# A change to a kernel

A Trainium2 kernel in raw Bass. Each change is traced through the code before it is run; then its result is given, and at the end why.

## The inputs

From the reference program:

~~~python
kernel_name = 'mk_sandwich_d1_jaxref_r4_3895c6'
_drawn_inputs = setup_inputs
def setup_inputs(seed: int=0):
    np.random.seed(seed)
    _w = jnp.asarray
    def _L0_attn_setup():
        import jax, jax.numpy as jnp
        import numpy as np
        import math
        B, S, D = (4, 512, 256)
        H = 16
        HD = D // H
        DL = 64
        LAMBDA_DECAY = 0.01
        key = jax.random.key(seed)
        ks = jax.random.split(key, 8)
        sc = lambda fan_in: 1.0 / math.sqrt(fan_in)
        return {'x': jax.random.normal(ks[0], (B, S, D), dtype=jnp.float32), 'W_q': jax.random.normal(ks[1], (D, D), dtype=jnp.float32) * sc(D), 'W_k': jax.random.normal(ks[2], (D, D), dtype=jnp.float32) * sc(D), 'W_v': jax.random.normal(ks[3], (D, D), dtype=jnp.float32) * sc(D), 'W_o': jax.random.normal(ks[4], (D, D), dtype=jnp.float32) * sc(D), 'W_down_kv': jax.random.normal(ks[5], (D, DL), dtype=jnp.float32) * sc(D), 'W_up_k': jax.random.normal(ks[6], (DL, D), dtype=jnp.float32) * sc(DL), 'W_up_v': jax.random.normal(ks[7], (DL, D), dtype=jnp.float32) * sc(DL)}
    _L0_attn_in = _L0_attn_setup()
    def _L0_ffn_setup():
        import jax, jax.numpy as jnp
        import numpy as np
        HIDDEN = 256
        N_ROUTED = 16
        N_SHARED = 2
        TOP_K = 2
        MID_R = HIDDEN // 4
        MID_S = HIDDEN // 2
        key = jax.random.key(seed)
        ks = jax.random.split(key, 8)
        s = 0.02
        return {'x': jax.random.normal(ks[0], (2, 256, HIDDEN), dtype=jnp.float32), 'router_w': jax.random.normal(ks[1], (HIDDEN, N_ROUTED), dtype=jnp.float32) * s, 'wg_r': jax.random.normal(ks[2], (N_ROUTED, HIDDEN, MID_R), dtype=jnp.float32) * s, 'wu_r': jax.random.normal(ks[3], (N_ROUTED, HIDDEN, MID_R), dtype=jnp.float32) * s, 'wd_r': jax.random.normal(ks[4], (N_ROUTED, MID_R, HIDDEN), dtype=jnp.float32) * s, 'wg_s': jax.random.normal(ks[5], (N_SHARED, HIDDEN, MID_S), dtype=jnp.float32) * s, 'wu_s': jax.random.normal(ks[6], (N_SHARED, HIDDEN, MID_S), dtype=jnp.float32) * s, 'wd_s': jax.random.normal(ks[7], (N_SHARED, MID_S, HIDDEN), dtype=jnp.float32) * s}
    _L0_ffn_in = _L0_ffn_setup()
    _d = {'L0_attn_x': _L0_attn_in['x'], 'L0_attn_W_q': _L0_attn_in['W_q'], 'L0_attn_W_k': _L0_attn_in['W_k'], 'L0_attn_W_v': _L0_attn_in['W_v'], 'L0_attn_W_o': _L0_attn_in['W_o'], 'L0_attn_W_down_kv': _L0_attn_in['W_down_kv'], 'L0_attn_W_up_k': _L0_attn_in['W_up_k'], 'L0_attn_W_up_v': _L0_attn_in['W_up_v'], 'L0_ffn_router_w': _L0_ffn_in['router_w'], 'L0_ffn_wg_r': _L0_ffn_in['wg_r'], 'L0_ffn_wu_r': _L0_ffn_in['wu_r'], 'L0_ffn_wd_r': _L0_ffn_in['wd_r'], 'L0_ffn_wg_s': _L0_ffn_in['wg_s'], 'L0_ffn_wu_s': _L0_ffn_in['wu_s'], 'L0_ffn_wd_s': _L0_ffn_in['wd_s']}
    _x0 = _d['L0_attn_x']
    _d['L0_attn_x'] = jax.random.normal(jax.random.fold_in(jax.random.key(seed), 1), (2, 2048, 256), dtype=_x0.dtype)
    del _x0
    return _d
def setup_inputs(seed=0):
    import zlib
    import numpy as np
    out = dict(_drawn_inputs(seed))
    spreads = {}
    factors = {}
    for name, (base, spread) in spreads.items():
        noise = np.random.default_rng([zlib.crc32(name.encode()), seed]).standard_normal(out[name].shape)
        drawn = base * np.exp(spread * noise) if base else spread * noise
        out[name] = jnp.asarray(drawn.astype(out[name].dtype))
    for name, factor in factors.items():
        out[name] = (out[name] * factor).astype(out[name].dtype)
    return out
~~~

## The kernel

This version passes the check below. Parts that the changes do not touch are left out, as marked.

~~~python
import numpy as np
import concourse.bass as bass
from concourse import mybir
from contextlib import ExitStack
F32 = mybir.dt.float32
U32 = mybir.dt.uint32
I32 = mybir.dt.int32
BF16 = mybir.dt.bfloat16
ALU = mybir.AluOpType
ACT = mybir.ActivationFunctionType
AX = mybir.AxisListType
P = 128
B, S, D = 2, 2048, 256
T = B * S
H, HD = 16, 16
LAT = 64
DECAY = 0.01
KD = D // P
STRIP = 32
KT = S // P
CH = 512
QC = S // CH
CT = CH // P
NB = T // CH
NE, MR = 16, 64
NSH, MS = 2, 128
HT = (NSH * MS + NE * MR) // P
EPT = P // MR
LN_EPS = 1e-5
TOP_EPS = 1e-9
SAFE = 60.0
PRIME = 2
def emit(nc, io):
    ctx = ExitStack()
    with ctx:
        sb = lambda n, s, d=F32: ctx.enter_context(nc.sbuf_tensor(n, s, d))
        sem = lambda n: ctx.enter_context(nc.semaphore(n))
        ident = sb("ident", [P, P])
        small = sb("small", [P, 1152])
        xT = sb("xT", [P, KD, T])
        V_all = sb("V_all", [P, B * H, KT, HD])
        decay = sb("decay", [P, 2, S])
        w_qk = sb("w_qk", [P, 2, KD, D])
        w_unit = sb("w_unit", [P, 2, KD, P])
        stack = sb("stack", [P, 2, 4, S], BF16)
        part = sb("part", [P, 2, 2, 3, CH], BF16)
        work = sb("work", [P, 13312])
        ps = ctx.enter_context(nc.psum_tensor("ps", [P, 8, CH], F32))
        dram = lambda n, s: nc.dram_tensor(n, s, F32, kind="Internal").ap()
        attn_dram = dram("attn_dram", [T, D])
        parts_dram = nc.dram_tensor("parts_dram", [4, 3, B * H, HD, S], BF16, kind="Internal").ap()
# ... lines 52 to 58 left out
def carve(t, at, *shape):
    n = int(np.prod(shape))
    v = t[:, at:at + n]
    names = "abcd"[:len(shape)]
    if len(shape) > 1:
        v = v.rearrange(f"p ({' '.join(names)}) -> p {' '.join(names)}", **{k: s for k, s in zip(names[1:], shape[1:])})
    return v
def prologue(nc, io, sem, ident, xT, V_all, decay, small, w_qk, work, ps, **_):
# ... lines 67 to 77 left out
    xn = carve(work, 8192, 2, CT, D)
    bn = carve(small, 0, NB, CT, 6)
    mv = carve(small, 192, NB, CT, 2)
    ve = carve(small, 256, NB, CT)
    rs = carve(small, 288, NB, CT)
    mhalf = carve(small, 320, CT)
    ident_in, w_in, dec_in = sem("ident_in"), sem("w_in"), sem("dec_in")
    dec_ones = sem("dec_ones")
    x_in = [sem(f"x_in{i}") for i in range(4)]
    kv_sum, kvT_ps, kvT_sb = sem("kv_sum"), sem("kvT_ps"), sem("kvT_sb")
    cT_ps, cT_sb, eff_ps, eff_sb = sem("cT_ps"), sem("cT_sb"), sem("eff_ps"), sem("eff_sb")
    stats, aggr, var_eps, rstd, xn_ready = sem("stats"), sem("aggr"), sem("var_eps"), sem("rstd"), sem("xn_ready")
    half_set, xT_ps, xT_sb, v_ps, v_sb = sem("half_set"), sem("xT_ps"), sem("xT_sb"), sem("v_ps"), sem("v_sb")
    x_dram = io["L0_attn_x"].rearrange("b s d -> (b s) d").rearrange("(n j p) d -> n p j d", j=CT, p=P)
    rows = lambda w: w.rearrange("(k p) n -> p k n", p=P)
    with nc.Block() as block:
        @block.sync
        def _(sp):
# ... lines 96 to 110 left out
        def _(pool):
# ... lines 112 to 117 left out
        def _(dve):
# ... lines 119 to 148 left out
        def _(pe):
# ... lines 150 to 164 left out
            for n in range(NB):
# ... lines 166 to 175 left out
                for j in range(CT):
                    if j % 2 == 0 and n >= 1:
                        pe.wait_ge(v_sb, 2 * (n - 1) + j // 2 + 1)
                    for k in range(KD):
                        at = (n * CT + j) * P
# ... lines 181 to 185 left out
        def _(act):
# ... lines 187 to 200 left out
def attention(nc, io, sb, sem, ident, xT, V_all, decay, small, w_qk, w_unit, stack, part, work, ps, attn_dram, parts_dram, **_):
# ... lines 202 to 206 left out
    split = carve(work, 12288, 2, CH)
# ... lines 208 to 225 left out
    s_ = {n: sem("a_" + n) for n in names}
    s_.update(att_out=sem("a_att_out"), stk0=sem("a_stk0"), stk1=sem("a_stk1"), out0=sem("a_out0"), out1=sem("a_out1"))
    cst_in, vg_set, stack_set, mneg_set = sem("cst_in"), sem("vg_set"), sem("stack_set"), sem("mneg_set")
    wait = lambda eng, name, v: eng.wait_ge(s_[name], v + PRIME)
    prime = lambda eng, *ns: [eng.sem_inc(s_[n], PRIME) for n in ns]
# ... lines 231 to 234 left out
    PPU = P // HD // 2
    ROWS = 6 * HD
# ... lines 237 to 274 left out
    with nc.Block() as block:
        @block.sync
        def _(sp):
            sp.dma_start(dmask, io["c_diag"][0]).then_inc(cst_in, 16)
            sp.dma_start(dmaskT, io["c_diag"][1]).then_inc(cst_in, 16)
            def load_stack(m, par):
                for kind in range(4):
                    for row, pt in enumerate((0, 0, 0, 1, 1, 2) if kind in (QL, QU) else (0, 1, 2, 0, 1, 0)):
                        src = parts_dram[kind, pt, bass.ds(m, 1)].rearrange("o d s -> (o d) s")
                        sp.dma_start(stack[row * HD:(row + 1) * HD, par, kind, :], src).then_inc(s_[f"stk{par}"], 16)
            def store_parts(unit, c, which, k):
                wait(sp, "prep_sb", k + 1)
                for a in range(2):
                    kind = 2 * which + a
                    dst = parts_dram[kind].rearrange("i h d s -> i (h d) s")
                    dst = dst[:, bass.ds(unit * P, P), bass.ds(c * CH, CH)].rearrange("i r s -> r i s")
                    sp.dma_start(dst, part[:, which, a]).then_inc(s_[f"out{which}"], 16)
            def store_att(it):
                wait(sp, "att_sb", 2 * it + 2)
                dst = attn_dram.rearrange("(b t p) (u d) -> b u p t d", b=B, p=P, d=2 * HD)
                sp.dma_start(dst[bass.ds(it // (H // 2), 1), bass.ds(it % (H // 2), 1)].rearrange("b u p t d -> p (b u t) d"), att).then_inc(s_["att_out"], 16)
            def shift_rows(m, par):
                wait(sp, "mx_link", 4 * (m + 1))
                for q in (QL, QU):
                    for i in range(3):
                        dst = stack[ROWS + i:ROWS + i + 1, par, q, :].rearrange("a (t p) -> a t p", p=P)
# ... lines 301 to 330 left out
        def _(pool):
# ... lines 332 to 346 left out
            def place_diagonal(n, par, kt):
# ... lines 348 to 350 left out
                at = slice(kt * P, (kt + 1) * P)
# ... lines 352 to 370 left out
        def _(dve):
            prime(dve, *"proj_free prep_link prep_sb o_sb rden_sb att_sb d_sb mx_mul mx_red mx_all mx_neg mx_link mx_part z_add bd bd_link flag".split())
            def prepare(c, which, k, bank):
                at = slice(c * CH, (c + 1) * CH) if isinstance(c, int) else bass.ds(c * CH, CH)
# ... lines 375 to 390 left out
            def set_flag(slot):
# ... lines 392 to 394 left out
                at = flags[:, slot:slot + 1] if isinstance(slot, int) else flags[:, bass.ds(slot, 1)]
                nc.vector.tensor_scalar(at, bound_new[:, 0:1], SAFE, None, ALU.is_gt).then_inc(s_["flag"], 1)
            def normalise(m, par):
# ... lines 398 to 405 left out
                dst = att[:, :, par * HD:(par + 1) * HD].rearrange("p (c j) d -> p j c d", c=QC)
# ... lines 407 to 416 left out
            def maxima(m, par, bank):
# ... lines 418 to 428 left out
                nc.vector.tensor_scalar(mneg[:, 0:KT], mneg[:, 0:KT], -1.0, None, ALU.mult).then_inc(s_["mx_neg"], 1)
# ... lines 430 to 437 left out
                nc.vector.tensor_tensor(mleft[0:KT], mrow[0:KT], mrow3[0:KT, 0], ALU.subtract).then_inc(s_["mx_link"], 1)
# ... lines 439 to 441 left out
                nc.vector.tensor_tensor(mrow3[0:KT, 2], mleft[0:KT], mrow3[0:KT, 1], ALU.subtract).then_inc(s_["mx_link"], 1)
                for c in range(QC):
                    wait(dve, "z_ps", m * QC + c + 1)
                    nc.vector.tensor_tensor(diag_s[:, par, chunk(c)], diag_s[:, par, chunk(c)], ps[:, bank], ALU.add).then_inc(s_["z_add"], 1)
            for par in range(2):
                nc.vector.memset(stack[ROWS:P, par, QL:QU + 1, :], 0.0).then_inc(stack_set, 1)
                nc.vector.memset(stack[ROWS:P, par, KL:KU + 1, :], 1.0).then_inc(stack_set, 1)
# ... lines 449 to 456 left out
            dve.sem_inc(s_["bd"], 1)
# ... lines 458 to 461 left out
            def pair(it, prep, first, last):
                for par in range(2):
# ... lines 464 to 470 left out
                    if par == 0:
                        wait(dve, "prep_sb", 2 * QC + 2 * it + 2 if prep else 2 * QC + 2 * (NPAIR - PPU))
                        dve.sem_inc(s_["bd"], 1)
# ... lines 474 to 481 left out
        def _(pe):
            prime(pe, *"proj_ps sc_ps pv_done oT_ps d_ps mx_ps mxT_ps z_ps".split())
            def project(at, which, bank):
                for k in range(KD):
                    m = nc.tensor.matmul(ps[:, bank], w_unit[:, which, k], xT[:, k, at:at + CH] if isinstance(at, int) else xT[:, k, bass.ds(at, CH)],
                                         start=k == 0, stop=k == KD - 1)
                m.then_inc(s_["proj_ps"], 1)
# ... lines 489 to 507 left out
            def diagonal(m, par, c, bank):
                for j in range(CT):
                    at = (c * CT + j) * P
# ... lines 511 to 513 left out
            def maxima(m, par, bank):
# ... lines 515 to 526 left out
                nc.tensor.transpose(ps[:, bank, 0:P], mneg, ident[:, :]).then_inc(s_["mxT_ps"], 1)
                wait(pe, "mx_link", 4 * m + 1)
                wait(pe, "mx_rows", (m + 1) * (6 * 16))
                for c in range(QC):
                    if c:
                        wait(pe, "z_add", m * QC + c)
                    nc.tensor.matmul(ps[:, bank], stack[ROWS:ROWS + 3, par, KL, 0:P], stack[ROWS:ROWS + 3, par, QL, chunk(c)],
                                     start=True, stop=True).then_inc(s_["z_ps"], 1)
            wait(pe, "w", 1)
            for k in range(2 * QC):
                if k:
                    wait(pe, "proj_free", k)
                project(k // 2 * CH, k % 2, ACC + 1)
# ... lines 540 to 549 left out
            def pair(it, prep, first, last):
                for par in range(2):
                    n = it * 2 + par
                    idle = ACC + 1 - par
                    end = last and par
                    wait(pe, "vg", n + 1)
                    for s in range(NSTEP):
# ... lines 557 to 559 left out
                        elif not (first and par == 0):
                            products(1 - par, n - 1, NSTEP - 2 + s)
                        scores(par, n, s, 1)
                        if s == 2 and not (first and par == 0):
                            transposes(n - 1, 1 - par)
                        if par == 0 and prep:
                            at = ((it // PPU + 1) // KD) * S + (it % PPU) * CH
                            if s == 5:
                                wait(pe, "w", it + 2)
                                if not first:
                                    wait(pe, "att_sb", n)
                                project(at, 0, idle)
                            if s == 8:
                                wait(pe, "proj_free", 2 * QC + 2 * it + 1)
                                project(at, 1, idle)
                        if s >= NSTEP - QC - 1 and s < NSTEP - 1 and not end:
# ... lines 576 to 578 left out
                            else:
# ... lines 580 to 582 left out
                                elif not (first and par == 0):
# ... lines 584 to 587 left out
                        guarded(pe, it + par, lambda: maxima(n + 1, 1 - par, idle), counts)
            pairs(pe, pair)
            for s in (NSTEP - 2, NSTEP - 1):
                products(1, B * H - 1, s)
            transposes(B * H - 1, 1)
        @block.scalar
        def _(act):
            prime(act, "exp_done", "dexp")
            def pair(it, prep, first, last):
                for par in range(2):
                    n = it * 2 + par
                    wait(act, "d_sb", (n + 1) * QC)
                    wait(act, "z_add", (n + 1) * QC)
                    nc.scalar.activation(diag_s[:, par], diag_s[:, par], ACT.Exp, scale=SCALE).then_inc(s_["dexp"], 1)
                    for s in range(NSTEP):
                        for half in range(2):
                            wait(act, "sc_ps", n * NHALF + 2 * s + half + 1)
                            if half == 0:
                                wait(act, "pv_done", buffer_used(par, n, s))
                            src = ps[:, half_of(s, half):half_of(s, half) + 2].rearrange("p a b -> p (a b)")
                            a, z = half * HALF, (half + 1) * HALF
                            own = s * P
                            parts = [(a, z)] if not a <= own < z else [x for x in ((a, own), (own + P, z)) if x[0] < x[1]]
                            for lo, hi in parts:
# ... lines 612 to 842 stand in the diff
    NR = HT - NSH
    def loop(eng, body):
        with eng.Fori(0, NB // 2) as i:
            for par in range(2):
                body(i * 2 + par, par, i)
# ... lines 848 to 854 stand in the diff
            loop(sp, body)
            for par in range(2):
                sp.wait_ge(out_done[par], 16 * NB // 2 + PRIME)
        @block.gpsimd
        def _(pool):
            for par in range(2):
                pool.sem_inc(out_done[par], PRIME)
            nc.gpsimd.memset(mhalf, -0.5).then_inc(half3, 1)
            pool.wait_ge(half3, 1)
            def body(n, par, i):
                pool.wait_ge(fve, n + 1)
                nc.gpsimd.tensor_tensor(rs, ve, mhalf, ALU.pow).then_inc(frs, 1)
            loop(pool, body)
        @block.scalar
        def _(act):
            act.sem_inc(gate_sb, PRIME)
            def body(n, par, i):
                for h in range(HT):
                    act.wait_ge(g_ps, n * HT + h + 1)
                    if h >= 2:
                        act.wait_ge(hu_sb, n * HT + h - 1 + PRIME)
                    else:
                        act.wait_ge(hu_sb, n * HT + PRIME)
                    nc.scalar.activation(gate[:, h % 2], ps[:, h % 2], ACT.Silu).then_inc(gate_sb, 1)
            loop(act, body)
# ... lines 880 to 886 stand in the diff
                    if h >= 2:
                        pe.wait_ge(gate_sb, n * HT + h - 1 + PRIME)
                    else:
                        pe.wait_ge(gate_sb, n * HT + PRIME)
                    for k in range(KD):
                        m = nc.tensor.matmul(ps[:, h % 2], w_up[:, 0, k, h], x(k), start=k == 0, stop=k == KD - 1)
                    m.then_inc(g_ps, 1)
                    if h >= 2:
                        pe.wait_ge(hu_sb, n * HT + h - 1 + PRIME)
                    else:
                        pe.wait_ge(hu_sb, n * HT + PRIME)
                    if h >= NSH:
                        pe.wait_ge(h_sb, n * NR + max(h - NSH - 1, 0) + PRIME)
                    for k in range(KD):
                        m = nc.tensor.matmul(ps[:, 2 + h % 2], w_up[:, 1, k, h], x(k), start=k == 0, stop=k == KD - 1)
                    m.then_inc(u_ps, 1)
                    if h >= NSH:
                        e = h - NSH
                        nc.tensor.matmul(ps[:, 4 + h % 2], sel[:, e], combT[:, bass.ds(n * CH, CH)], start=True, stop=True).then_inc(c_ps, 1)
                pe.wait_ge(h_sb, (n + 1) * NR + PRIME)
                pe.wait_ge(hu_sb, (n + 1) * HT + PRIME)
                pe.wait_ge(fzn, n + PRIME)
                for j in range(CT):
                    for h in range(HT):
                        m = nc.tensor.matmul(ps[:, 6 + j // 2, (j % 2) * D:(j % 2 + 1) * D], hid[:, par, h, j * P:(j + 1) * P], w_dn[:, h],
                                             start=h == 0, stop=h == HT - 1)
                m.then_inc(dn_ps, 1)
            loop(pe, body)
        @block.vector
        def _(dve):
            for own in (hu_sb, h_sb, fzn):
                dve.sem_inc(own, PRIME)
            def body(n, par, i):
                dve.wait_ge(dn_ps, n + PRIME)
                for h in range(HT):
                    dve.wait_ge(u_ps, n * HT + h + 1)
                    dve.wait_ge(gate_sb, n * HT + h + 1 + PRIME)
                    nc.vector.tensor_tensor(hid[:, par, h], gate[:, h % 2], ps[:, 2 + h % 2], ALU.mult).then_inc(hu_sb, 1)
                    if h >= NSH:
                        dve.wait_ge(c_ps, n * NR + h - NSH + 1)
                        dve.wait_ge(hu_sb, n * HT + h + 1 + PRIME)
                        nc.vector.tensor_tensor(hid[:, par, h], hid[:, par, h], ps[:, 4 + h % 2], ALU.mult).then_inc(h_sb, 1)
                y = lambda j: ps[:, 6 + j // 2, (j % 2) * D:(j % 2 + 1) * D]
                dve.wait_ge(dn_ps, n + 1 + PRIME)
                for j in range(CT):
                    i_ = nc.vector.bn_stats(bn[:, j], y(j))
                i_.then_inc(fchain, 1)
                dve.wait_ge(fchain, n * 2 + 1)
                nc.vector.memset(ve, LN_EPS)
                for j in range(CT):
                    i_ = nc.vector.bn_aggr(mv[:, j], bn[:, j])
                i_.then_inc(fchain, 1)
                dve.wait_ge(fchain, n * 2 + 2)
                nc.vector.tensor_tensor(ve, ve, mv[:, :, 1], ALU.add).then_inc(fve, 1)
                dve.wait_ge(frs, n + 1)
                for j in range(CT):
                    i_ = nc.vector.tensor_scalar(zn[:, j], y(j), mv[:, j, 0:1], rs[:, j:j + 1], ALU.subtract, ALU.mult)
                i_.then_inc(fzn, 1)
                dve.wait_ge(fzn, n + 1 + PRIME)
                dve.wait_ge(out_done[par], i * 16 + PRIME)
                nc.vector.tensor_tensor(res[:, par], zn, x1[:, bass.ds(n * CT, CT), :], ALU.add).then_inc(fres, 1)
            loop(dve, body)
_INS = ["L0_attn_x", "L0_attn_W_q", "L0_attn_W_k", "L0_attn_W_v", "L0_attn_W_o", "L0_attn_W_down_kv", "L0_attn_W_up_k",
        "L0_attn_W_up_v", "L0_ffn_router_w", "L0_ffn_wg_r", "L0_ffn_wu_r", "L0_ffn_wd_r", "L0_ffn_wg_s", "L0_ffn_wu_s",
        "L0_ffn_wd_s"]
def constants():
    t = np.arange(S, dtype=np.float64) - S // 2
    decay = np.exp(np.array([-DECAY, DECAY])[:, None, None] * np.broadcast_to(t, (STRIP, S)))
    s, q = np.arange(P)[:, None], np.arange(P)[None, :]
    diag = np.where(s > q, np.exp(-2 * DECAY * (s - q)), 1.0)
# ... lines 957 to 963 stand in the diff
    import numpy as _np
    import concourse.bacc as _bacc
    from concourse import mybir as _mybir
    from concourse.bass_utils import run_bass_kernel_spmd as _run
    nc = _bacc.Bacc("TRN2", target_bir_lowering=False, num_devices=1)
    arrays, io = {}, {}
    for name, a in [(n, _np.ascontiguousarray(inputs[n])) for n in _INS] + list(constants().items()):
        arrays[f"in_{name}"] = a
        io[name] = nc.dram_tensor(f"in_{name}", a.shape, _mybir.dt.from_np(a.dtype), kind="ExternalInput").ap()
    io["out"] = nc.dram_tensor("out_0", (B, S, D), _mybir.dt.float32, kind="ExternalOutput").ap()
    emit(nc, io)
    r = _run(nc, [arrays], core_ids=[0])
    return r.results[0]["out_0"]
~~~

## The check

Each version is built for the chip and then run in the instruction-level simulator with its race detector on. The run must end, and the outputs must be finite and agree with the reference within bounds. A version can fail by a data race, a semaphore race, a deadlock, NaN or inf, wrong values, a read of memory that it has not written, or a refusal by the build. The simulator fills memory that was never written with NaN and refuses most reads of bytes that still belong to an earlier tile.

## Change 1, to the kernel above

~~~diff
--- before.py
+++ after.py
@@ -612,231 +612,312 @@
                                 e = nc.scalar.activation(probs[:, probs_of(par, s), lo:hi], src[:, lo - a:hi - a], ACT.Exp, scale=SCALE)
                             e.then_inc(s_["exp_done"], 1)
             pairs(act, pair)
-def router(nc, io, sem, ident, xT, V_all, decay, small, w_qk, stack, work, ps, attn_dram, **_):
+def comb_views(decay, w_unit):
+    combT = decay[0:3 * NE].rearrange("p a t -> p (a t)").bitcast(BF16)[:, 0:T]
+    sel = w_unit[0:3 * NE].rearrange("p a k n -> p (a k n)").bitcast(BF16).rearrange("p (h m) -> p h m", m=P)
+    return combT, sel
+def router(nc, io, sem, ident, xT, V_all, decay, small, w_qk, w_unit, stack, part, work, ps, attn_dram, **_):
     x1 = V_all[:, :, :, :].rearrange("p h k d -> p h (k d)")
-    combT = decay[0:NE].rearrange("p a t -> p (a t)")
+    combT, sel = comb_views(decay, w_unit)
+    NT = T // P
     at_in = carve(work, 0, 2, CT, D)
     x_in = carve(work, 2048, 2, CT, D)
     aT = carve(work, 4096, KD, CH)
     yn = carve(work, 5120, CT, D)
     xn = carve(work, 6144, CT, D)
-    x1b = carve(work, 7168, CT, D)
-    x2s = carve(work, 8192, KD, CH)
-    w_r = carve(work, 9216, KD, NE)
-    bn = carve(small, 0, CT, 6)
-    mv = carve(small, 32, CT, 2)
-    ve = carve(small, 48, CT)
-    rs = carve(small, 56, CT)
-    mhalf = carve(small, 64, CT)
-    lmax = carve(small, 72, CT)
-    lsub = carve(small, 80, CT, NE)
-    ex = carve(small, 144, CT, NE)
-    zsum = carve(small, 208, CT)
-    top = carve(small, 216, CT, 8)
-    den = carve(small, 248, CT)
-    wts = carve(small, 256, CT, 2)
-    idxf = carve(small, 272, CT, 8)
-    first = carve(small, 304, CT, NE)
-    comb = carve(small, 368, CT, NE)
-    iota = carve(small, 432, NE)
-    idx = carve(small, 448, CT, 8).bitcast(U32)
+    x1b = carve(work, 7168, 2, CT, D)
+    x2s = carve(work, 9216, KD, CH)
+    w_r = carve(work, 10240, KD, NE)
+    lg = carve(work, 10272, NT, NE)
+    sel_f = carve(work, 12288, HT - NSH, P)[0:3 * NE]
+    bn1, bn2 = carve(small, 0, CT, 6), carve(small, 24, CT, 6)
+    mv1, mv2 = carve(small, 48, CT, 2), carve(small, 56, CT, 2)
+    var1, var2 = carve(small, 64, CT), carve(small, 68, CT)
+    rstd1, rstd2 = carve(small, 72, CT), carve(small, 76, CT)
+    mhalf, neg_mean, shift2 = carve(small, 80, CT), carve(small, 84, CT), carve(small, 88, CT)
+    iota = carve(small, 96, NE)
+    lmax, zsum, den = carve(small, 112, NT), carve(small, 144, NT), carve(small, 176, NT)
+    wts = carve(small, 208, NT, 2)
+    ident_b = carve(small, 272, P // 2).bitcast(BF16)
+    tail = part[:, :, :, :, :].rearrange("p a b i c -> p (a b i c)").bitcast(F32)
+    ex, comb, first = (carve(tail, i * NT * NE, NT, NE) for i in range(3))
+    comb3 = carve(tail, 3 * NT * NE, NT * 3 * NE // 2).bitcast(BF16).rearrange("p (t e) -> p t e", t=NT)
+    top = carve(tail, 2304, NT, 8)
+    idx = carve(tail, 2560, NT, 8).bitcast(U32)
+    idxf = carve(tail, 2816, NT, 8)
+    names = "aT_sb y_used x2_ps x2_sb lg_ps lg_sb x1_used".split()
+    s_ = {n: sem("r_" + n) for n in names}
+    wait = lambda eng, name, v: eng.wait_ge(s_[name], v + PRIME)
+    prime = lambda eng, *ns: [eng.sem_inc(s_[n], PRIME) for n in ns]
     a_in, xr_in, c_in = [sem(f"a_in{i}") for i in range(2)], [sem(f"xr_in{i}") for i in range(2)], sem("c_in")
-    aT_ps, aT_sb, y_ps, dve_c, ve1, rs1, x1_sb, ve2, rs2, xn_sb = (sem(n) for n in (
-        "aT_ps", "aT_sb", "y_ps", "dve_c", "ve1", "rs1", "x1_sb", "ve2", "rs2", "xn_sb"))
-    x2_ps, x2_sb, x2_cp, lg_ps, lsub_sb, ex_sb, comb_sb, cT_ps2, cT_sb2, half2, x1_cp = (sem(n) for n in (
-        "x2_ps", "x2_sb", "x2_cp", "lg_ps", "lsub_sb", "ex_sb", "comb_sb", "cT_ps2", "cT_sb2", "half2", "x1_cp"))
+    aT_ps, y_ps, dve_c, ve1, rs1, x1_sb, ve2, rs2, sh2, xn_sb = (sem(n) for n in (
+        "aT_ps", "y_ps", "dve_c", "ve1", "rs1", "x1_sb", "ve2", "rs2", "sh2", "xn_sb"))
+    top_c, lsub_sb, ex_sb, comb_sb, comb_ps, comb_out, pool_set = (sem(n) for n in (
+        "top_c", "lsub_sb", "ex_sb", "comb_sb", "comb_ps", "comb_out", "pool_set"))
     ffn_in = sem("ffn_in")
     a_dram = attn_dram.rearrange("(n j p) d -> p n j d", j=CT, p=P)
     x_dram = io["L0_attn_x"].rearrange("b s d -> (b s) d").rearrange("(n j p) d -> p n j d", j=CT, p=P)
     w_up, w_dn = ffn_weights(stack)
     w_o = w_qk[:, 0]
+    y_of = lambda par, j: ps[:, 2 + 2 * par + j // 2, (j % 2) * D:(j % 2 + 1) * D]
+    rows_of = lambda n: slice(n * CH, (n + 1) * CH) if isinstance(n, int) else bass.ds(n * CH, CH)
     def loop(eng, body):
         with eng.Fori(0, NB // 2) as i:
             for par in range(2):
                 body(i * 2 + par, par, i)
+    def skewed(eng, body):
+        with eng.Fori(0, NB // 2 - 1) as i:
+            for j in range(2):
+                body(i * 2 + j + 1, 1 - j, False)
+        body(NB - 1, 1, True)
     with nc.Block() as block:
         @block.sync
         def _(sp):
+            sp.dma_start(at_in[:, 0], a_dram[:, 0]).then_inc(a_in[0], 16)
             sp.dma_start(w_o, io["L0_attn_W_o"].rearrange("(k p) n -> p k n", p=P)).then_inc(c_in, 16)
+            sp.dma_start(x_in[:, 0], x_dram[:, 0]).then_inc(xr_in[0], 16)
+            sp.dma_start(at_in[:, 1], a_dram[:, 1]).then_inc(a_in[1], 16)
             sp.dma_start(w_r, io["L0_ffn_router_w"].rearrange("(k p) n -> p k n", p=P)).then_inc(c_in, 16)
             sp.dma_start(iota, io["c_iota"]).then_inc(c_in, 16)
-            sp.dma_start(at_in[:, 0], a_dram[:, 0]).then_inc(a_in[0], 16)
-            sp.dma_start(x_in[:, 0], x_dram[:, 0]).then_inc(xr_in[0], 16)
-            sp.dma_start(at_in[:, 1], a_dram[:, 1]).then_inc(a_in[1], 16)
+            sp.dma_start(sel_f, io["c_sel"]).then_inc(c_in, 16)
             sp.dma_start(x_in[:, 1], x_dram[:, 1]).then_inc(xr_in[1], 16)
             rows = lambda w: w.rearrange("(k p) m -> p k m", p=P)
-            for i, (r, s) in enumerate((("L0_ffn_wg_r", "L0_ffn_wg_s"), ("L0_ffn_wu_r", "L0_ffn_wu_s"))):
-                for e in range(NSH):
-                    sp.dma_start(w_up[:, i, :, e], rows(io[s][e])).then_inc(ffn_in, 16)
-                for e in range(NE):
-                    dst = w_up[:, i, :, NSH + e // EPT, (e % EPT) * MR:(e % EPT + 1) * MR]
-                    sp.dma_start(dst, rows(io[r][e])).then_inc(ffn_in, 16)
+            def reload(n, par):
+                sp.wait_ge(aT_ps, n + 1)
+                sp.dma_start(at_in[:, par], a_dram[:, bass.ds(n + 2, 1)].rearrange("p o j d -> p (o j) d")).then_inc(a_in[par], 16)
+                sp.wait_ge(x1_sb, n + 1)
+                sp.dma_start(x_in[:, par], x_dram[:, bass.ds(n + 2, 1)].rearrange("p o j d -> p (o j) d")).then_inc(xr_in[par], 16)
+            def expert_weights(i, first, count):
+                r, s = ("L0_ffn_wg_r", "L0_ffn_wu_r")[i], ("L0_ffn_wg_s", "L0_ffn_wu_s")[i]
+                for e in range(first, first + count):
+                    if e < NSH:
+                        dst, src = w_up[:, i, :, e], io[s][e]
+                    else:
+                        e -= NSH
+                        dst, src = w_up[:, i, :, NSH + e // EPT, (e % EPT) * MR:(e % EPT + 1) * MR], io[r][e]
+                    sp.dma_start(dst, rows(src)).then_inc(ffn_in, 16)
+            NW = NSH + NE
+            reload(0, 0)
+            expert_weights(0, 0, NW // 2)
+            reload(1, 1)
+            expert_weights(0, NW // 2, NW // 2)
+            reload(2, 0)
+            expert_weights(1, 0, NW // 2)
+            reload(3, 1)
+            expert_weights(1, NW // 2, NW // 2)
+            reload(4, 0)
+            reload(5, 1)
             sp.dma_start(w_dn[:, 0:NSH], io["L0_ffn_wd_s"].rearrange("e m d -> m e d")).then_inc(ffn_in, 16)
             sp.dma_start(w_dn[:, NSH:], io["L0_ffn_wd_r"].rearrange("(h e) m d -> (e m) h d", e=EPT)).then_inc(ffn_in, 16)
-            with sp.Fori(0, NB // 2 - 1) as i:
-                for par in range(2):
-                    n = i * 2 + par
-                    sp.wait_ge(aT_ps, n + 1)
-                    sp.dma_start(at_in[:, par], a_dram[:, bass.ds(n + 2, 1)].rearrange("p o j d -> p (o j) d")).then_inc(a_in[par], 16)
-                    sp.wait_ge(x1_sb, n + 1)
-                    sp.dma_start(x_in[:, par], x_dram[:, bass.ds(n + 2, 1)].rearrange("p o j d -> p (o j) d")).then_inc(xr_in[par], 16)
-            sp.wait_ge(ffn_in, 16 * (2 * (NSH + NE) + 2))
+            sp.wait_ge(ffn_in, 16 * (2 * NW + 2))
         @block.gpsimd
         def _(pool):
-            pool.sem_inc(x2_cp, PRIME)
-            nc.gpsimd.memset(mhalf, -0.5).then_inc(half2, 1)
-            pool.wait_ge(half2, 1)
+            nc.gpsimd.memset(mhalf, -0.5).then_inc(pool_set, 1)
+            nc.gpsimd.tensor_copy(ident_b, ident[:, :]).then_inc(pool_set, 1)
+            pool.wait_ge(pool_set, 2)
             def body(n, par, i):
                 pool.wait_ge(ve1, n + 1)
-                nc.gpsimd.tensor_tensor(rs, ve, mhalf, ALU.pow).then_inc(rs1, 1)
+                nc.gpsimd.tensor_tensor(rstd1, var1, mhalf, ALU.pow).then_inc(rs1, 1)
                 pool.wait_ge(ve2, n + 1)
-                nc.gpsimd.tensor_tensor(rs, ve, mhalf, ALU.pow).then_inc(rs2, 1)
-                pool.wait_ge(x2_sb, 2 * n + 2)
-                nc.gpsimd.tensor_copy(xT[:, :, bass.ds(n * CH, CH)], x2s).then_inc(x2_cp, 1)
+                nc.gpsimd.tensor_tensor(rstd2, var2, mhalf, ALU.pow).then_inc(rs2, 1)
+                pool.wait_ge(rs2, n + 1)
+                nc.gpsimd.tensor_tensor(shift2, neg_mean, rstd2, ALU.mult).then_inc(sh2, 1)
             loop(pool, body)
+            pool.wait_ge(c_in, 4 * 16)
+            nc.gpsimd.tensor_copy(sel, sel_f).then_inc(pool_set, 1)
         @block.vector
         def _(dve):
+            prime(dve, "y_used")
+            LINKS = 5
             def body(n, par, i):
                 count = [0]
                 def link(ins):
                     count[0] += 1
                     ins.then_inc(dve_c, 1)
                     dve.wait_ge(dve_c, n * LINKS + count[0])
-                def stats(src):
-                    for j in range(CT):
-                        i_ = nc.vector.bn_stats(bn[:, j], src(j))
-                    link(i_)
-                    nc.vector.memset(ve, LN_EPS)
-                    for j in range(CT):
-                        i_ = nc.vector.bn_aggr(mv[:, j], bn[:, j])
-                    link(i_)
-                    return nc.vector.tensor_tensor(ve, ve, mv[:, :, 1], ALU.add)
-                y = lambda j: ps[:, 2 + j // 2, (j % 2) * D:(j % 2 + 1) * D]
-                dve.wait_ge(y_ps, n + 1 + PRIME)
-                stats(y).then_inc(ve1, 1)
+                dve.wait_ge(y_ps, n + 1)
+                for j in range(CT):
+                    i_ = nc.vector.bn_stats(bn1[:, j], y_of(par, j))
+                link(i_)
+                nc.vector.memset(var1, LN_EPS)
+                for j in range(CT):
+                    i_ = nc.vector.bn_aggr(mv1[:, j], bn1[:, j])
+                link(i_)
+                nc.vector.tensor_tensor(var1, var1, mv1[:, :, 1], ALU.add).then_inc(ve1, 1)
                 dve.wait_ge(rs1, n + 1)
                 for j in range(CT):
-                    i_ = nc.vector.tensor_scalar(yn[:, j], y(j), mv[:, j, 0:1], rs[:, j:j + 1], ALU.subtract, ALU.mult)
+                    i_ = nc.vector.tensor_scalar(yn[:, j], y_of(par, j), mv1[:, j, 0:1], rstd1[:, j:j + 1], ALU.subtract, ALU.mult)
+                i_.then_inc(s_["y_used"], 1)
+                dve.wait_ge(xr_in[par], i * 16 + 16)
+                wait(dve, "x1_used", n - 1)
+                wait(dve, "y_used", n + 1)
+                nc.vector.tensor_tensor(x1b[:, par], yn, x_in[:, par], ALU.add).then_inc(x1_sb, 1)
+                dve.wait_ge(x1_sb, n + 1)
+                for j in range(CT):
+                    i_ = nc.vector.bn_stats(bn2[:, j], x1b[:, par, j])
                 link(i_)
-                dve.wait_ge(xr_in[par], i * 16 + 16)
-                nc.vector.tensor_tensor(x1b, yn, x_in[:, par], ALU.add).then_inc(x1_sb, 1)
-                dve.wait_ge(x1_sb, n + 1)
-                nc.vector.tensor_copy(x1[:, bass.ds(n * CT, CT), :], x1b)
-                stats(lambda j: x1b[:, j]).then_inc(ve2, 1)
-                dve.wait_ge(rs2, n + 1)
-                for j in range(CT):
-                    i_ = nc.vector.tensor_scalar(xn[:, j], x1b[:, j], mv[:, j, 0:1], rs[:, j:j + 1], ALU.subtract, ALU.mult)
-                i_.then_inc(xn_sb, 1)
-                dve.wait_ge(lg_ps, n + 1 + PRIME)
-                lg = ps[:, 6, 0:CT * NE].rearrange("p (j e) -> p j e", j=CT)
-                bc = lambda v, w: v.unsqueeze(2).to_broadcast([P, CT, w])
-                link(nc.vector.tensor_reduce(lmax, lg, AX.X, ALU.max))
-                nc.vector.tensor_tensor(lsub, lg, bc(lmax, NE), ALU.subtract).then_inc(lsub_sb, 1)
-                dve.wait_ge(ex_sb, n + 1)
-                nc.vector.tensor_reduce(zsum, ex, AX.X, ALU.add)
-                for j in range(CT):
-                    i_ = nc.vector.max(top[:, j], ex[:, j])
+                if i is not None:
+                    wait(dve, "x1_used", n)
+                nc.vector.memset(var2, LN_EPS)
+                for j in range(CT):
+                    i_ = nc.vector.bn_aggr(mv2[:, j], bn2[:, j])
                 link(i_)
-                nc.vector.scalar_tensor_tensor(den, zsum, TOP_EPS, top[:, :, 0], ALU.mult, ALU.add)
-                for j in range(CT):
-                    i_ = nc.vector.max_index(idx[:, j], top[:, j], ex[:, j])
-                link(i_)
-                nc.vector.tensor_copy(idxf, idx)
-                link(nc.vector.tensor_tensor(den, den, top[:, :, 1], ALU.add))
-                link(nc.vector.reciprocal(den, den))
-                link(nc.vector.tensor_tensor(wts, top[:, :, 0:2], bc(den, 2), ALU.mult))
-                for j in range(CT):
-                    i_ = nc.vector.tensor_scalar(first[:, j], iota, idxf[:, j, 0:1], wts[:, j, 0:1], ALU.is_equal, ALU.mult)
-                for j in range(CT):
-                    i_ = nc.vector.tensor_scalar(comb[:, j], iota, idxf[:, j, 1:2], wts[:, j, 1:2], ALU.is_equal, ALU.mult)
-                link(i_)
-                nc.vector.tensor_tensor(comb, comb, first, ALU.add).then_inc(comb_sb, 1)
-                dve.wait_ge(comb_sb, n + 1 + PRIME)
+                nc.vector.tensor_scalar(neg_mean, mv2[:, :, 0], -1.0, None, ALU.mult)
+                link(nc.vector.tensor_tensor(var2, var2, mv2[:, :, 1], ALU.add))
+                dve.sem_inc(ve2, 1)
                 assert count[0] == LINKS, count
-            LINKS = 12
-            for own in (xn_sb, comb_sb):
-                dve.sem_inc(own, PRIME)
-            dve.wait_ge(c_in, 48)
             loop(dve, body)
+            done = [0]
+            def step(ins):
+                done[0] += 1
+                ins.then_inc(top_c, 1)
+                dve.wait_ge(top_c, done[0])
+            bc = lambda v, w: v.unsqueeze(2).to_broadcast([P, NT, w])
+            dve.wait_ge(c_in, 4 * 16)
+            wait(dve, "lg_sb", NB)
+            step(nc.vector.tensor_reduce(lmax, lg, AX.X, ALU.max))
+            nc.vector.tensor_tensor(lg, lg, bc(lmax, NE), ALU.subtract).then_inc(lsub_sb, 1)
+            dve.wait_ge(ex_sb, 1)
+            nc.vector.tensor_reduce(zsum, ex, AX.X, ALU.add)
+            for t in range(NT):
+                i_ = nc.vector.max(top[:, t], ex[:, t])
+            step(i_)
+            for t in range(NT):
+                i_ = nc.vector.max_index(idx[:, t], top[:, t], ex[:, t])
+            nc.vector.scalar_tensor_tensor(den, zsum, TOP_EPS, top[:, :, 0], ALU.mult, ALU.add)
+            step(i_)
+            nc.vector.tensor_copy(idxf, idx)
+            step(nc.vector.tensor_tensor(den, den, top[:, :, 1], ALU.add))
+            nc.vector.tensor_tensor(first, iota.unsqueeze(1).to_broadcast([P, NT, NE]), bc(idxf[:, :, 0], NE), ALU.is_equal)
+            nc.vector.tensor_tensor(comb, iota.unsqueeze(1).to_broadcast([P, NT, NE]), bc(idxf[:, :, 1], NE), ALU.is_equal)
+            step(nc.vector.reciprocal(den, den))
+            step(nc.vector.tensor_tensor(wts, top[:, :, 0:2], bc(den, 2), ALU.mult))
+            nc.vector.tensor_tensor(first, first, bc(wts[:, :, 0], NE), ALU.mult)
+            step(nc.vector.tensor_tensor(comb, comb, bc(wts[:, :, 1], NE), ALU.mult))
+            step(nc.vector.tensor_tensor(comb, comb, first, ALU.add))
+            step(nc.vector.tensor_copy(comb3[:, :, 0:NE], comb))
+            step(nc.vector.tensor_tensor(comb, comb, comb3[:, :, 0:NE], ALU.subtract))
+            step(nc.vector.tensor_copy(comb3[:, :, NE:2 * NE], comb))
+            nc.vector.tensor_tensor(comb3[:, :, 2 * NE:], comb, comb3[:, :, NE:2 * NE], ALU.subtract).then_inc(comb_sb, 1)
+            for n in range(0, NB, 2):
+                dve.wait_ge(comb_ps, n + 1)
+                nc.vector.tensor_copy(combT[:, n * CH:(n + 1) * CH], ps[0:3 * NE, n]).then_inc(comb_out, 1)
         @block.tensor
         def _(pe):
-            for own in (y_ps, lg_ps):
-                pe.sem_inc(own, PRIME)
-            pe.wait_ge(c_in, 48)
-            def body(n, par, i):
+            prime(pe, "x2_ps", "lg_ps")
+            def transpose_att(n, par, i):
                 pe.wait_ge(a_in[par], i * 16 + 16)
-                pe.wait_ge(aT_sb, n * 2 + PRIME)
+                wait(pe, "lg_sb", n - 2)
                 for k in range(KD):
                     for j in range(CT):
                         m = nc.tensor.transpose(ps[:, k, j * P:(j + 1) * P], at_in[:, par, j, k * P:(k + 1) * P], ident[:, :])
                 m.then_inc(aT_ps, 1)
-                pe.wait_ge(aT_sb, 2 * n + 2 + PRIME)
-                pe.wait_ge(xn_sb, n + PRIME)
+            def project(n, par):
+                wait(pe, "aT_sb", 2 * n + 2)
+                wait(pe, "y_used", n - 1)
                 for j in range(CT):
                     for k in range(KD):
-                        m = nc.tensor.matmul(ps[:, 2 + j // 2, (j % 2) * D:(j % 2 + 1) * D], aT[:, k, j * P:(j + 1) * P], w_o[:, k],
-                                             start=k == 0, stop=k == KD - 1)
+                        m = nc.tensor.matmul(y_of(par, j), aT[:, k, j * P:(j + 1) * P], w_o[:, k], start=k == 0, stop=k == KD - 1)
                 m.then_inc(y_ps, 1)
-                pe.wait_ge(xn_sb, n + 1 + PRIME)
+            def transpose_normed(n):
+                pe.wait_ge(xn_sb, n + 1)
+                wait(pe, "x2_sb", 2 * n)
                 for k in range(KD):
                     for j in range(CT):
-                        m = nc.tensor.transpose(ps[:, 4 + k, j * P:(j + 1) * P], xn[:, j, k * P:(k + 1) * P], ident[:, :])
-                m.then_inc(x2_ps, 1)
-                pe.wait_ge(x2_sb, 2 * n + 2)
-                pe.wait_ge(comb_sb, n + PRIME)
+                        m = nc.tensor.transpose(ps[:, 6 + k, j * P:(j + 1) * P], xn[:, j, k * P:(k + 1) * P], ident[:, :])
+                m.then_inc(s_["x2_ps"], 1)
+            def logits(n, copied):
+                wait(pe, "x2_sb", 2 * n + 2)
+                wait(pe, "aT_sb", copied)
                 for j in range(CT):
                     for k in range(KD):
-                        m = nc.tensor.matmul(ps[:, 6, j * NE:(j + 1) * NE], x2s[:, k, j * P:(j + 1) * P], w_r[:, k],
+                        m = nc.tensor.matmul(ps[:, 0, j * NE:(j + 1) * NE], x2s[:, k, j * P:(j + 1) * P], w_r[:, k],
                                              start=k == 0, stop=k == KD - 1)
-                m.then_inc(lg_ps, 1)
-                pe.wait_ge(comb_sb, n + 1 + PRIME)
-                pe.wait_ge(cT_sb2, n + PRIME)
-                for j in range(CT):
-                    m = nc.tensor.transpose(ps[0:NE, 7, j * P:(j + 1) * P], comb[:, j], ident[:, :])
-                m.then_inc(cT_ps2, 1)
-            loop(pe, body)
+                m.then_inc(s_["lg_ps"], 1)
+            pe.wait_ge(c_in, 4 * 16)
+            transpose_att(0, 0, 0)
+            project(0, 0)
+            transpose_att(1, 1, 0)
+            def body(n, par, last):
+                project(n, par)
+                if not last:
+                    transpose_att(n + 1, 1 - par, (n + 1 - (1 - par)) // 2)
+                transpose_normed(n - 1)
+                logits(n - 1, 2 * NB if last else 2 * n + 4)
+            skewed(pe, body)
+            transpose_normed(NB - 1)
+            logits(NB - 1, 2 * NB)
+            pe.wait_ge(pool_set, 2)
+            pe.wait_ge(comb_sb, 1)
+            wait(pe, "lg_sb", NB)
+            for n in range(NB):
+                for j in range(CT):
+                    m = nc.tensor.matmul(ps[0:3 * NE, n, j * P:(j + 1) * P], comb3[:, n * CT + j], ident_b, start=True, stop=True)
+                m.then_inc(comb_ps, 1)
         @block.scalar
         def _(act):
-            for own in (aT_sb, cT_sb2):
-                act.sem_inc(own, PRIME)
-            def body(n, par, i):
+            prime(act, "aT_sb", "x2_sb", "lg_sb", "x1_used")
+            def copy_att(n):
                 act.wait_ge(aT_ps, n + 1)
-                act.wait_ge(y_ps, n + PRIME)
                 for k in range(KD):
-                    nc.scalar.copy(aT[:, k], ps[:, k]).then_inc(aT_sb, 1)
-                act.wait_ge(x2_ps, n + 1)
-                act.wait_ge(lg_ps, n + PRIME)
-                act.wait_ge(x2_cp, n + PRIME)
+                    nc.scalar.copy(aT[:, k], ps[:, k]).then_inc(s_["aT_sb"], 1)
+            def second_norm(n, par):
+                act.wait_ge(sh2, n + 1)
+                wait(act, "x2_ps", n)
+                for j in range(CT):
+                    i_ = nc.scalar.activation(xn[:, j], x1b[:, par, j], ACT.Identity, bias=shift2[:, j:j + 1], scale=rstd2[:, j:j + 1])
+                i_.then_inc(xn_sb, 1)
+                at = slice(n * CT, (n + 1) * CT) if isinstance(n, int) else bass.ds(n * CT, CT)
+                nc.scalar.copy(x1[:, at, :], x1b[:, par]).then_inc(s_["x1_used"], 1)
+            def copy_normed(n):
+                wait(act, "x2_ps", n + 1)
+                wait(act, "lg_ps", n)
                 for k in range(KD):
-                    nc.scalar.copy(x2s[:, k], ps[:, 4 + k]).then_inc(x2_sb, 1)
-                act.wait_ge(lsub_sb, n + 1)
-                nc.scalar.activation(ex, lsub, ACT.Exp).then_inc(ex_sb, 1)
-                act.wait_ge(cT_ps2, n + 1)
-                nc.scalar.copy(combT[:, bass.ds(n * CH, CH)], ps[0:NE, 7]).then_inc(cT_sb2, 1)
-            loop(act, body)
+                    nc.scalar.copy(x2s[:, k], ps[:, 6 + k])
+                    nc.scalar.copy(xT[:, k, rows_of(n)], ps[:, 6 + k]).then_inc(s_["x2_sb"], 1)
+            def copy_logits(n):
+                wait(act, "lg_ps", n + 1)
+                at = slice(n * CT, (n + 1) * CT) if isinstance(n, int) else bass.ds(n * CT, CT)
+                nc.scalar.copy(lg[:, at, :], ps[:, 0, 0:CT * NE].rearrange("p (j e) -> p j e", j=CT)).then_inc(s_["lg_sb"], 1)
+            copy_att(0)
+            copy_att(1)
+            def body(n, par, last):
+                second_norm(n - 1, 1 - par)
+                if not last:
+                    copy_att(n + 1)
+                copy_normed(n - 1)
+                copy_logits(n - 1)
+            skewed(act, body)
+            second_norm(NB - 1, 1)
+            copy_normed(NB - 1)
+            copy_logits(NB - 1)
+            act.wait_ge(lsub_sb, 1)
+            nc.scalar.activation(ex, lg, ACT.Exp).then_inc(ex_sb, 1)
+            for n in range(1, NB, 2):
+                act.wait_ge(comb_ps, n + 1)
+                nc.scalar.copy(combT[:, n * CH:(n + 1) * CH], ps[0:3 * NE, n]).then_inc(comb_out, 1)
 def ffn_weights(stack):
     big = stack[:, :, :, :].rearrange("p a b s -> p (a b s)").bitcast(F32)
     n = 2 * KD * HT * P
     w_up = big[:, 0:n].rearrange("p (i k h m) -> p i k h m", i=2, k=KD, h=HT)
     w_dn = big[:, n:n + HT * D].rearrange("p (h d) -> p h d", h=HT)
     return w_up, w_dn
-def experts(nc, io, sem, ident, xT, V_all, decay, small, w_qk, part, stack, work, ps, **_):
+def experts(nc, io, sem, xT, V_all, decay, small, w_unit, part, stack, work, ps, **_):
     x1 = V_all[:, :, :, :].rearrange("p h k d -> p h (k d)")
-    combT = decay[0:NE].rearrange("p a t -> p (a t)")
+    combT, sel = comb_views(decay, w_unit)
     w_up, w_dn = ffn_weights(stack)
     hid = carve(work, 0, 2, HT, CH)
     gate = carve(work, 10240, 2, CH)
     tail = part[:, :, :, :, :].rearrange("p a b i c -> p (a b i c)").bitcast(F32)
     zn = tail[:, 0:CT * D].rearrange("p (j d) -> p j d", j=CT)
     res = tail[:, CT * D:3 * CT * D].rearrange("p (a j d) -> p a j d", a=2, j=CT)
-    sel = w_qk[0:NE].rearrange("p a k n -> p (a k n)").rearrange("p (h m) -> p h m", m=P)
     bn = carve(small, 0, CT, 6)
     mv = carve(small, 32, CT, 2)
     ve = carve(small, 48, CT)
     rs = carve(small, 56, CT)
     mhalf = carve(small, 64, CT)
-    sel_in, g_ps, u_ps, c_ps, gate_sb, hu_sb, h_sb, dn_ps = (sem(n) for n in (
-        "sel_in", "g_ps", "u_ps", "c_ps", "gate_sb", "hu_sb", "h_sb", "dn_ps"))
+    g_ps, u_ps, c_ps, gate_sb, hu_sb, h_sb, dn_ps = (sem(n) for n in (
+        "g_ps", "u_ps", "c_ps", "gate_sb", "hu_sb", "h_sb", "dn_ps"))
     fchain, fve, frs, fzn, fres, half3 = (sem(n) for n in ("fchain", "fve", "frs", "fzn", "fres", "half3"))
     out_done = [sem(f"out_done{i}") for i in range(2)]
     out_dram = io["out"].rearrange("b s d -> (b s) d").rearrange("(n j p) d -> p n j d", j=CT, p=P)
@@ -848,7 +929,6 @@
     with nc.Block() as block:
         @block.sync
         def _(sp):
-            sp.dma_start(sel, io["c_sel"]).then_inc(sel_in, 16)
             def body(n, par, i):
                 sp.wait_ge(fres, n + 1)
                 sp.dma_start(out_dram[:, bass.ds(n, 1)].rearrange("p o j d -> p (o j) d"), res[:, par]).then_inc(out_done[par], 16)
@@ -880,7 +960,6 @@
         @block.tensor
         def _(pe):
             pe.sem_inc(dn_ps, PRIME)
-            pe.wait_ge(sel_in, 16)
             def body(n, par, i):
                 for h in range(HT):
                     x = lambda k: xT[:, k, bass.ds(n * CH, CH)]
@@ -957,7 +1036,7 @@
     sel = np.zeros((NE, HT - NSH, P))
     for e in range(NE):
         sel[e, e // EPT, (e % EPT) * MR:(e % EPT + 1) * MR] = 1.0
-    out = {"c_ident": np.eye(P), "c_decay": decay, "c_diag": np.stack([diag, diag.T]), "c_sel": sel,
+    out = {"c_ident": np.eye(P), "c_decay": decay, "c_diag": np.stack([diag, diag.T]), "c_sel": np.tile(sel, (3, 1, 1)),
            "c_iota": np.tile(np.arange(NE), (P, 1))}
     return {k: np.ascontiguousarray(v, dtype=np.float32) for k, v in out.items()}
 def kernel(**inputs):
~~~

### Trace

1. The hunks, in the diff's order.
- `comb_views`: `combT` becomes bf16 on `decay[0:48]`; `sel` becomes bf16 on `w_unit[0:48]`.
- `router` head: new carves in `work`, `small` and `part` (`tail`); semaphores `aT_sb y_used x2_ps x2_sb lg_ps lg_sb x1_used`, primed by 2, and plain ones.
- SP: loads reordered, `c_sel` moved here, `reload(0..5)` interleaved with expert weights.
- Pool: `ident_b`, `rstd1`, `rstd2`, `shift2`, `sel`.
- DVE: loop of 5 links, then one batched top-2 over 32 tiles with `top_c`.
- PE and ACT: skewed pipelines on banks 0-7, then `comb_ps`.
- `experts`: `sel` load and its wait removed. `constants`: `c_sel` tiled to 48 rows.

2. Layout. In `work`, `x1b` is 7168..9216, `x2s` ..10240, `w_r` ..10272, `lg` ..10784, and `sel_f` 12288..13312, exactly the end. In `small`, `wts` ends at 272 and `ident_b` takes 64 words to 336. In `tail` (3072 words), `ex`, `comb` and `first` reach 1536, `comb3` adds 768 to 2304, `top` reaches 2560, `idx` 2816, `idxf` 3072. Nothing overlaps. `sel` is 512 fp32 = 1024 bf16 = 8 x 128, and HT-NSH = 8; `combT` takes 4096 of 8192 bf16.

3. Loads. `c_in` gets four DMAs, and PE, DVE and Pool wait for all 64. `reload(0,0)` waits `aT_ps` 1 before overwriting `at_in[:, 0]`, then `x1_sb` 1 before `x_in[:, 0]`; the loads reach n=7 through `reload(5,1)`. The consumer at n=2 waits `a_in[0]` 32, since `(n + 1 - (1 - par)) // 2` at loop n=1, par=1 gives 1. Each parity semaphore has one load in flight.

4. Can `copy_att(n+1)` overwrite `aT` under `project(n)`, now that its `y_ps` wait is gone? It waits `aT_ps` n+2, raised by a transpose issued after `project(n)`. The Trainium skill's TensorE page states that matmuls complete in program order, so that increment covers the projection's reads.

5. Bank 0 is shared by attention transposes and logits. At loop n=1, `transpose_att(2)` waits `lg_sb` 0+2; no logits have run and `project(1)` waited `aT_sb` 4+2. `logits(0, 6)` waits for `copy_att(2)`. At n=4, `transpose_att(5)` waits `lg_sb` 3+2, so copies 0..2 are out, and logits 2 was the latest. At n=7, `logits(6, 16)` needs all 16 copies, already made. The bank is handed over properly.

6. `y_of` uses banks 2,3 or 4,5. `project(n)` waits `y_used` n-1, so tile n-2 has been read. Banks 6,7: `transpose_normed(n)` waits `x2_sb` 2n. `xn` is guarded by `x2_ps` n and `x2s` by `lg_ps` n. The unsignalled `x2s` copy precedes the signalled `xT` copy on ACT's strict FIFO.

7. Deadlock? ACT trip n first needs `sh2` n, hence DVE tile n-1. It then needs PE's `transpose_att(n+1)`, which needs `copy_att(n)` and `copy_logits(n-2)`, both from ACT's previous trip. DVE tile n's wait `x1_used` n needs only ACT's first step of trip n. There is no cycle through n=1, n=4 or n=7.

8. DVE and Pool statistics. The five links are `bn1`, `mv1`, `bn2`, `mv2`, `var2`. `neg_mean` precedes the linked `var2` add, and `ve2` is raised only after that wait. Before rewriting `var2` or `neg_mean`, `wait(dve, "x1_used", n)` ensures that ACT finished tile n-1, which itself followed `sh2`. `shift2` waits for `rs2` on Pool. Both `x1b` halves are held by `x1_used` n-1.

9. The batched tail: every same-engine dependency there relies on `step`, which puts an increment on the instruction passed and waits for it. `lmax` is stepped before the subtraction; `zsum` and `top` lie at or before the stepped last `max`, which raises `top_c` to 2. Next come:
`i_ = nc.vector.max_index(idx[:, t], top[:, t], ex[:, t])`
`nc.vector.scalar_tensor_tensor(den, zsum, TOP_EPS, top[:, :, 0], ALU.mult, ALU.add)`
`step(i_)`
Which instruction does this step cover? `i_` still names the `max_index` of t=31. The write of `den` is issued after it and carries no increment. `top_c` reaches 3 when `max_index` ends, perhaps while the `den` write is in flight.

10. The next lines are `tensor_copy(idxf, idx)` and `step(nc.vector.tensor_tensor(den, den, top[:, :, 1], ALU.add))`. The copy reads `idx`, which is covered. The add reads and rewrites `den`, and no wait since the `scalar_tensor_tensor` covers that write. The removed code issued the `den` write before the `max_index` loop, so `link(i_)` covered it; the order was reversed.

11. Does queue order rescue it? The skill's VectorE page says that the pipeline flush is not a visibility fence and that a same-engine read-after-write needs a semaphore. It also reports that one intervening DVE operation removed the stale read in measurement. The unsignalled `tensor_copy` stands between, so values may well come out right. It supplies no semaphore ordering, however, and a race detector judges by ordering. The write-read and write-write pairs on `den` (small 176..208) remain open.

12. The rest of the tail. `first` and `comb` read `idxf`, covered by the stepped later add; the stepped `reciprocal` follows both. `wts` is stepped, the two multiplications are closed by the second one's step, and each link of the bf16 split has its own. `comb_sb` closes the final piece before PE reads it.

13. Final matmuls: `comb3[:, n * CT + j]` is [128, 48] bf16 against `ident_b`, giving 48 x 128 in bank n. PE waits `pool_set` 2, which Pool itself waited for before the third increment. DVE copies even banks and ACT odd ones, after `comb_ps`. The three bf16 pieces are summed by the 48-row `sel`, so fp32 precision is kept. `sel` is complete before the experts block. How `emit` passes `w_unit` and `part` is left out; `attention` already takes both by name.

14. Weighing: banks, buffers, counts and the deadlock question close. One fault remains, present on every run: the `den` write sits behind the instruction that signals for it. The expected first failure is the race detector reporting a DVE read of `den` unordered with its write. The intervening copy is the main reason it might go unreported.

Verdict before the run: it fails with a data race (chance of passing: 13 in 100).

### Result

The version failed with a data race.

~~~text
RaceCondition: Single-core race (core 0)
READ(small) without proper synchronization with prior op WRITE(small) which is DVE instruction #904, but this READ is only synchronized with DVE instructions through #903.
Prior Instruction I-10610 : DVE TensorScalarPtr out=[dt.float32@small_set+176:[[1152, 128], [1, 32]]] in=[dt.float32@small_set+144:[[1152, 128], [1, 32]], 0.000000001, dt.float32@part_set+2304:[[3072, 128], [8, 32]]] op0=AluOpType.mult reverse0=False op1=AluOpType.add reverse1=False apply_transpose=False is_tensor_scalar_addr=False is_scalar_tensor_tensor=True is_tensor_tensor_scan=False negate_second_output=False 
Current Instruction I-10613 : DVE TensorTensor out=[dt.float32@small_set+176:[[1152, 128], [1, 32]]] in=[dt.float32@small_set+176:[[1152, 128], [1, 32]], dt.float32@part_set+2305:[[3072, 128], [8, 32]]] op=AluOpType.add  update:S[top_c]++1
~~~

## Trying a fix

Steps 9 and 10 found this fault: I-10610 (DVE #904) is the `den` write at `small`+176, I-10613 the add, and #903 the `max_index` that `step(i_)` signals. The repair tried here puts the `den` write ahead of that signalled instruction; no other printed `step` shows the slip.

~~~diff
--- before.py
+++ after.py
@@ -783,7 +783,7 @@
                 i_ = nc.vector.max(top[:, t], ex[:, t])
             step(i_)
+            nc.vector.scalar_tensor_tensor(den, zsum, TOP_EPS, top[:, :, 0], ALU.mult, ALU.add)
             for t in range(NT):
                 i_ = nc.vector.max_index(idx[:, t], top[:, t], ex[:, t])
-            nc.vector.scalar_tensor_tensor(den, zsum, TOP_EPS, top[:, :, 0], ALU.mult, ALU.add)
             step(i_)
             nc.vector.tensor_copy(idxf, idx)
~~~

The `den` write now precedes the `max_index` loop, so the increment on its last instruction covers both `idx` and `den`, as in the removed code. Its inputs `zsum` and `top` were already closed by the previous step, and no `top_c` count changes. The remaining risk is a second fault later in the run, in the bf16 split, the `comb_ps` matmuls or the experts block, which the stop at I-10613 may have hidden. Chance of passing: 85 in 100.

The patched version passed the check.

The run confirms that the reported pair on `den` is ordered and that the rest of the check passes; the patched version was not run on a chip. The patch cures the fault: it swaps the issue order, adds no wait, and gives up no part of the change. Wrapping the `scalar_tensor_tensor` in `step` in its old place, with `step(i_)` kept, should also order the pair, at the price of one more `top_c` count; that form was not run.

## Why change 1 failed

The rule, borne out by the code and the message, is that a `top_c` increment covers the instruction that carries it and the DVE instructions before that one, and nothing issued later.

On a chip the outcome is unclear (not run). The Trainium skill's VectorE page says the pipeline flush does not make a same-engine read-after-write safe, but also reports that one intervening DVE op removed the stale read, and `tensor_copy` stands between here. That is a measurement, not a guaranteed ordering.

The trace in hindsight. Steps 9 and 10 decided it, and both hold. The result settles step 11's doubt: the intervening copy does not satisfy the detector. Step 11's write-write pair on `den` is not named by the message. Step 13 left the argument passing in `emit` open, since those lines are left out; the patched version ran through it. The patched version supports the closures of banks, counts and deadlock in the simulator only.

To carry over. When same-engine DVE instructions are reordered around a step that signals through a saved instruction variable, check that every write the next reader needs is issued no later than the instruction that variable names, or is covered by another wait ahead of that reader.
